# A change to a kernel

A Trainium2 kernel in raw Bass. Each change is traced through the code before it is run; then its result is given, and at the end why.

## The inputs

From the reference program:

~~~python
kernel_name = 'mk_decoder_preln_d4_seqx_r8_66ca7a'
~~~

The reference program's inputs, by name, type and shape:

~~~text
x: float32 [1, 1024, 128]
ctx_1024: float32 [1, 6404, 128]
mask_SxS_bc0: bool [1024, 1024]
mask_BxSxS2_if1: int32 [1, 1024, 6404]
mask_BxS2_bk0: bool [1, 6404]
mask_BxS2_if0: int32 [1, 6404]
L0_attn_Wq: float32 [128, 128]
L0_attn_Wk: float32 [32, 128]
L0_attn_Wv: float32 [32, 128]
L0_attn_Wp: float32 [128, 128]
L0_attn_q_gain: float32 [16]
L0_xattn_Wq: float32 [128, 128]
L0_xattn_Wk: float32 [128, 128]
L0_xattn_Wv: float32 [128, 128]
L0_xattn_hist_W: float32 [128, 256]
L0_xattn_hist_b: float32 [256]
L0_xattn_hist_ln_g: float32 [256]
L0_xattn_hist_ln_b: float32 [256]
L0_xattn_ctx_W1: float32 [256, 64]
L0_xattn_ctx_b1: float32 [64]
L0_xattn_ctx_W2: float32 [64, 1]
L0_xattn_ctx_b2: float32 [1]
L0_xattn_kg_W1: float32 [256, 128]
L0_xattn_kg_b1: float32 [128]
L0_xattn_kg_ln_g: float32 [128]
L0_xattn_kg_ln_b: float32 [128]
L0_xattn_kg_W2: float32 [128, 144]
L0_xattn_kg_b2: float32 [144]
L0_xattn_proj_W: float32 [128, 128]
L0_xattn_proj_b: float32 [128]
L0_ffn_Wg: float32 [128, 8]
L0_ffn_W1: float32 [8, 128, 256]
L0_ffn_W2: float32 [8, 256, 128]
L1_attn_time_decay: float32 [128]
L1_attn_time_first: float32 [128]
L1_attn_time_mix_k: float32 [1, 1, 128]
L1_attn_time_mix_v: float32 [1, 1, 128]
L1_attn_time_mix_r: float32 [1, 1, 128]
L1_attn_W_key: float32 [128, 128]
L1_attn_W_value: float32 [128, 128]
L1_attn_W_receptance: float32 [128, 128]
L1_attn_W_output: float32 [128, 128]
L1_xattn_Wq: float32 [128, 128]
L1_xattn_Wk: float32 [128, 128]
L1_xattn_Wv: float32 [128, 128]
L1_xattn_Wo: float32 [128, 128]
L1_xattn_bo: float32 [128]
L1_ffn_W1: float32 [128, 512]
L1_ffn_b1: float32 [512]
L1_ffn_W2: float32 [512, 128]
L1_ffn_b2: float32 [128]
L2_attn_w_qkv: float32 [384, 128]
L2_attn_w_out: float32 [128, 128]
L2_attn_b_out: float32 [128]
L2_attn_proj: float32 [8, 16, 128]
L2_xattn_q_w: float32 [128, 128]
L2_xattn_q_b: float32 [128]
L2_xattn_kv_w: float32 [128, 256]
L2_xattn_kv_b: float32 [256]
L2_xattn_proj_w: float32 [128, 128]
L2_xattn_proj_b: float32 [128]
L2_ffn_gate_w: bfloat16 [32, 128]
L2_ffn_bias: float32 [32]
L2_ffn_W1: bfloat16 [32, 128, 64]
L2_ffn_W3: bfloat16 [32, 128, 64]
L2_ffn_W2: bfloat16 [32, 64, 128]
L2_ffn_sw1: bfloat16 [64, 128]
L2_ffn_sw3: bfloat16 [64, 128]
L2_ffn_sw2: bfloat16 [128, 64]
L3_attn_Wq: float32 [4, 128, 128]
L3_attn_Wk: float32 [4, 128, 128]
L3_attn_Wv: float32 [4, 128, 128]
L3_attn_Wg: float32 [4, 128, 128]
L3_attn_Wo: float32 [4, 128, 128]
L3_attn_W1: float32 [4, 128, 256]
L3_attn_W2: float32 [4, 256, 128]
L3_attn_ln_scale: float32 [128]
L3_attn_ln_bias: float32 [128]
L3_attn_gn_scale: float32 [4, 128]
L3_attn_gn_bias: float32 [4, 128]
L3_xattn_Wk: float32 [128, 128]
L3_xattn_bk: float32 [128]
L3_xattn_Wv: float32 [128, 128]
L3_xattn_bv: float32 [128]
L3_xattn_Wq: float32 [128, 128]
L3_xattn_bq: float32 [128]
L3_xattn_Woff: float32 [80, 128]
L3_xattn_boff: float32 [80]
L3_xattn_Wo: float32 [128, 128]
L3_xattn_bo: float32 [128]
L3_ffn_W1: float32 [8, 128, 512]
L3_ffn_b1: float32 [8, 512]
L3_ffn_W2: float32 [8, 512, 128]
L3_ffn_b2: float32 [8, 128]
~~~

## The kernel

This version passes the check below. Parts that the changes do not touch are left out, as marked.

~~~python
from contextlib import ExitStack
import concourse.bass as bass
from concourse import mybir
P = 128
T = 1024
NT = T // P
D = 128
H = 16
HD = D // H
S = 6404
KT = (S + P - 1) // P
SP = KT * P
BANK = 512
# ... lines 14 to 75 left out
def setup(k, need):
# ... lines 77 to 81 left out
    with Stage(nc) as s:
# ... lines 83 to 111 left out
        def _(dve):
# ... lines 113 to 116 left out
            for rows in (slice(0, 64), slice(64, 128)):
                for cols in (slice(0, 64), slice(64, 128)):
                    nc.vector.tensor_scalar(k.split[rows, cols], k.ident[rows, rows], LOWER, None, ALU.mult).then_inc(zeroed, 1)
# ... lines 120 to 142 left out
        both = s.sb("both", [P, NT, 2])
# ... lines 144 to 207 left out
def row(k, name, n, at=0):
    return k.dram[name][at:at + n].partition_broadcast(P)
def project(k, srcT, tiles, w, n, dst, bias=None, act=None):
    nc = k.nc
    per = BANK // n
# ... lines 213 to 253 left out
def project_add(k, srcT, w, bias=None):
    nc = k.nc
    with Stage(nc) as s:
# ... lines 257 to 268 left out
        def _(dve):
            o = InOrder(dve, order)
            for b in range(2):
                part = k.x[:, 4 * b:4 * b + 4, :]
# ... lines 273 to 358 left out
def choice_ffn(k):
    nc, dr = k.nc, k.dram
    E, F = 8, 256
# ... lines 362 to 537 left out
def linear_attention(k):
    nc, dr = k.nc, k.dram
    HH, HW = 8, 16
    with Stage(nc) as s:
# ... lines 542 to 545 left out
        same = s.sb("same", [P, P])
# ... lines 547 to 576 left out
        with Stage(nc) as g:
# ... lines 578 to 587 left out
            scores = g.sem("scores")
            prod_ready = g.sem("prod_ready")
            sums = g.sem("sums")
# ... lines 591 to 593 left out
            def _(pe):
# ... lines 595 to 600 left out
                def score(h):
                    if h >= 1:
                        pe.wait_ge(prod_ready, h)
                    for t in range(NT):
                        last = nc.tensor.matmul(k.ps[:, 4 + t // 4, (t % 4) * P:(t % 4 + 1) * P],
                                                feat[:, h % 2, T + t * P:T + (t + 1) * P], feat[:, h % 2, t * P:(t + 1) * P],
                                                start=True, stop=True)
                    last.then_inc(scores, 1)
# ... lines 609 to 631 left out
            def _(dve):
# ... lines 633 to 642 left out
                def feature(h):
                    dve.wait_ge(powers, h + 1)
                    if h >= 2:
                        dve.wait_ge(scores, h - 1)
                    nc.vector.scalar_tensor_tensor(out=feat[:, h % 2, :], in0=both, scalar=0.0, in1=low[:],
                                                   op0=ALU.max, op1=ALU.add).then_inc(feat_ready, 1)
                def kept_within(h):
                    dve.wait_ge(scores, h + 1)
# ... lines 651 to 680 left out
def routed_ffn(k):
    nc, dr = k.nc, k.dram
    E, F, TOP = 32, 64, 4
    PLACES = 2 * (2 * 256) * TOP // E
    PAIRS = E // 2
    with Stage(nc) as s:
        gateT = s.sb("gateT", [2 * E, BANK])
        spread = s.sb("spread", [2 * E, PAIRS, P])
# ... lines 689 to 691 left out
        with Stage(nc) as g:
            raw = g.sb("raw", [P, 3, E * F], BF16)
            before = g.sb("before", [P, P])
            bias = g.sb("bias", [P, E])
            normalise(k, loads=[(raw[:, 0, :].rearrange("p (e f) -> p e f", e=E), dr["L2_ffn_W1"].rearrange("e d f -> d e f")),
                     (raw[:, 1, :].rearrange("p (e f) -> p e f", e=E), dr["L2_ffn_W3"].rearrange("e d f -> d e f")),
                     (raw[:, 2, :].rearrange("p (e d) -> p e d", d=D), dr["L2_ffn_W2"].rearrange("(q b) i d -> (b i) q d", b=2)),
                     (before[:], dr["c_before"]), (bias[:], row(k, "L2_ffn_bias", E)), (spread[0:E], dr["c_spread"]),
                     (spread[E:2 * E], dr["c_spread"])])
            scores = g.sb("scores", [P, NT, E])
# ... lines 702 to 723 left out
            def _(pe):
# ... lines 725 to 729 left out
                nc.tensor.matmul(k.ps[:, 1, 0:NT * E], before[:], sel[:].rearrange("p t e -> p (t e)"), start=True,
                                 stop=False, skip_group_check=True)
                for a in range(1, NT):
                    last = nc.tensor.matmul(k.ps[:, 1, a * E:NT * E], k.ones[:],
                                            sel[:, 0:NT - a, :].rearrange("p t e -> p (t e)"), start=False,
                                            stop=(a == NT - 1), skip_group_check=True)
# ... lines 736 to 741 left out
            def _(act):
                act.wait_ge(logits, 1)
                nc.scalar.activation(scores[:].rearrange("p t e -> p (t e)"), k.ps[:, 0, 0:NT * E], ACT.Sigmoid).then_inc(sig, 1)
            @block.vector
            def _(dve):
                o = InOrder(dve, order)
                dve.wait_ge(sig, 1)
                o.step(nc.vector.tensor_tensor(keys[:], scores[:], mid(bias[:], NT), ALU.add))
# ... lines 750 to 762 left out
                o.step(nc.vector.tensor_tensor(scores[:], scores[:], sel[:], ALU.mult))
                o.step(nc.vector.tensor_reduce(red[:], scores[:], AX.X, ALU.add))
                o.step(nc.vector.tensor_scalar(red[:], red[:], 1e-12, None, ALU.max))
                o.step(nc.vector.reciprocal(red[:], red[:]))
                o.step(nc.vector.tensor_tensor(scores[:], scores[:], bc(red[:], [P, NT, E]), ALU.mult))
                dve.wait_ge(counts, 1)
                o.step(nc.vector.tensor_scalar(eq[:].rearrange("p t e -> p (t e)"), k.ps[:, 1, 0:NT * E], float(PLACES), None, ALU.is_lt))
                nc.vector.tensor_tensor(sel[:], scores[:], eq[:], ALU.mult).then_inc(gate_ready, 1)
                dve.wait_ge(turned, 1)
                o.step(nc.vector.tensor_copy(gateT[:], k.ps[0:2 * E, 2, :]))
        with Stage(nc) as g:
# ... lines 774 to 786 left out
            def _(pe):
                def up_products(q):
# ... lines 789 to 801 left out
                    if q < PAIRS:
                        if q >= 1:
                            pe.wait_ge(hid_ready, q)
                        for b in range(2):
                            half = slice(b * E, b * E + E)
                            last = nc.tensor.matmul(k.ps[:, 4 + b, :], spread[half, q, :], gateT[half, :], start=True, stop=True)
                        last.then_inc(gates_up, 1)
                def down_product(q):
                    pe.wait_ge(hid_ready, q + 1)
                    for t in range(NT):
                        m = P if q < PAIRS else F
                        w = wc[:, q, :] if q < PAIRS else k.wT["L2_ffn_sw2"][:]
                        last = nc.tensor.matmul(k.ps[:, 6 + t // 4, (t % 4) * P:(t % 4 + 1) * P],
                                                hid[0:m, q % 2, t * P:(t + 1) * P], w, start=(q == 0 and t % 4 == 0), stop=(q == PAIRS),
                                                skip_group_check=True)
# ... lines 817 to 831 left out
            def _(dve):
# ... lines 833 to 846 left out
                for b in range(2):
                    part = k.x[:, 4 * b:4 * b + 4, :]
                    dve.wait_ge(used, PAIRS + 1)
                    o.step(nc.vector.tensor_tensor(part, part, k.ps[:, 6 + b, :].rearrange("p (t d) -> p t d", d=D), ALU.add))
# ... lines 851 to 859 left out
PAIRS = H // 2
# ... lines 861 to 866 left out
        rows = g.sb("rows", [P, KT, D])
# ... lines 868 to 917 left out
def context_sides(k, ctxT, wk, wv, bk, bv):
    nc = k.nc
    groups = [range(a, min(a + 4, KT)) for a in range(0, KT, 4)]
    with Stage(nc) as s:
        whole = s.sb("whole", [P, 3, BANK])
        rest = s.sb("rest", [P, 3, BANK])
        parts = s.sb("parts", [P, 3, 3, BANK], BF16)
# ... lines 925 to 953 left out
        def _(act):
            for g, ts in enumerate(groups):
# ... lines 956 to 960 left out
                nc.scalar.activation(whole[:, g % 3, 0:n], k.ps[:, g % 3, 0:n], ACT.Identity,
                                     bias=0.0 if bk is None else bk).then_inc(whole_ready, 1)
                nc.scalar.activation(parts[:, g % 3, 0, 0:n], k.ps[:, g % 3, 0:n], ACT.Identity,
                                     bias=0.0 if bk is None else bk).then_inc(high_ready, 1)
        @block.vector
        def _(dve):
            dve.wait_ge(ones_set, 2)
            for g, ts in enumerate(groups):
# ... lines 969 to 973 left out
                nc.vector.tensor_tensor(rest[:, g % 3, 0:n], whole[:, g % 3, 0:n], parts[:, g % 3, 0, 0:n], ALU.subtract).then_inc(rest_ready, 1)
# ... lines 975 to 978 left out
                for a in range(2):
                    dst = vall[:, :, a, ts[0]:ts[-1] + 1, a, 0:HD].rearrange("p h t d -> p t h d")
                    mine = src.rearrange("p t (h a) d -> p t h a d", a=2)[:, :, :, a, :]
                    if bv is None:
                        nc.vector.tensor_copy(dst, mine).then_inc(values_kept, 1)
                    else:
                        both = bv.rearrange("p (h a d) -> p h a d", a=2, d=HD)[:, :, a, :].unsqueeze(1).to_broadcast([P, len(ts), H // 2, HD])
                        nc.vector.tensor_tensor(dst, mine, both, ALU.add).then_inc(values_kept, 1)
# ... lines 987 to 1000 left out
        def _(sp):
            for g, ts in enumerate(groups):
# ... lines 1003 to 1006 left out
                if g in leave:
                    first, last = leave[g], ts[-1] + 1
                    sp.wait_ge(values_kept, 2 * (g + 1))
                    sp.wait_ge(strips_cleared, 8)
                    sp.dma_start(k.values_dram[:, :, first:last, :].rearrange("p h t d -> p h (t d)"),
                                 vall[:].rearrange("p h a t b d -> p (h a) t (b d)")[:, :, first:last, :].rearrange("p h t d -> p h (t d)")).then_inc(values_stored, 16)
# ... lines 1013 to 1015 left out
def end_row(k, masked):
    nc, dr = k.nc, k.dram
    full, rest = S // P, S % P
    with Stage(nc) as s:
# ... lines 1020 to 1028 left out
        def _(dve):
            nc.vector.memset(lost[:], 0).then_inc(zeroed, 1)
            dve.wait_ge(zeroed, 1)
            dve.wait_ge(loaded, 48 if masked is not None else 16)
            nc.vector.scalar_tensor_tensor(out=ends16[:], in0=lost[:], scalar=MINUS_INF, in1=ends[:], op0=ALU.mult, op1=ALU.min).then_inc(done, 1)
        @block.sync
        def _(sp):
            sp.dma_start(ends[:], dr["c_end_rows"]).then_inc(loaded, 16)
            if masked is not None:
# ... lines 1038 to 1043 left out
HALVES = 2 * PAIRS
TWO_ONES = 1.0 + 127 * 2.0 ** -16
CHUNKS = [(a, min(a + BANK, SP)) for a in range(0, SP, BANK)]
# ... lines 1047 to 1051 left out
EARLY = 24
def pieces():
    early = [c for c in range(len(CHUNKS)) if CHUNKS[c][1] <= EARLY * P]
    rest = [c for c in range(len(CHUNKS)) if c not in early]
    return [(m, c, a) for cs in (early, rest) for m in range(4) for c in cs for a in range(2)]
def both_of(h, first, last):
    return [[("piece", h, i), ("piece", h, i + 1)] for i in range(first, last, 2)]
def programme():
    n = len(pieces())
    out = [("queries", 0)] + [("piece", 0, i) for i in range(n)] + [("queries", 1)]
    out += [("piece", 1, i) for i in range(4)] + [("shifted", 0)] + [("piece", 1, i) for i in range(4, LEAD)]
    spread = []
    for h in range(HALVES):
        parts = both_of(h + 1, LEAD, n) if h + 1 < HALVES else []
        if h + 2 < HALVES:
# ... lines 1067 to 1073 stand in the diff
        for i in range(WEIGHS):
            late.setdefault((h * KT + min(2 * i + 1, KT - 1)) // 2 + 1, []).append(("weigh", h, i))
        late.setdefault(((h + 1) * KT - 1) // 2 + 2, []).append(("sums", h))
    for g in range(HALVES * KT // 2):
        out += [("scores", 2 * g)] + spread[2 * g] + late.pop(g, []) + spread[2 * g + 1]
    for g in sorted(late):
        out += late[g]
    return out
def cross(k, q, out, mask8=None, maskT=None):
    nc = k.nc
    half = pieces()
    slots = 6
    steps = programme()
    ring_at, last_piece = {}, {}
    for e in steps:
        if e[0] in ("piece", "queries", "shifted", "sums"):
            ring_at[e] = len(ring_at)
            if e[0] == "piece":
                last_piece[e[1], ring_at[e] % RING] = e
    with Stage(nc) as s:
        kturned = s.sb("kturned", [P, 2, SP], BF16)
        qstack = s.sb("qstack", [P, 3, 4, 2, SLOT], BF16)
        qturned = s.sb("qturned", [P, 3, BANK], BF16)
# ... lines 1097 to 1102 left out
        sums = s.sb("sums", [P, 2, BANK])
        inverse = s.sb("inverse", [P, 4, 2])
        junk = s.sb("junk", [P, RING, BANK], BF16)
        nothing = s.sb("nothing", [P, BANK], mybir.dt.uint8)
# ... lines 1107 to 1116 left out
        ring_filled = s.sem("ring_filled")
# ... lines 1118 to 1127 left out
        def ring(e):
            return k.ps[:, 5 + ring_at[e] % RING, :]
# ... lines 1130 to 1137 left out
        def _(sp):
            def keys(h, part):
                lo, hi = ((0, EARLY * P), (EARLY * P, SP))[part]
                for a in range(2):
                    row0 = 16 * (h % PAIRS) + 8 * a
                    for slot, which in enumerate((0, 0, 0, 1, 1, 2)):
                        at = a * SLOT + slot * HD
                        sp.dma_start(kturned[at:at + HD, h % 2, lo:hi],
                                     k.keys_dram[which, row0:row0 + HD, lo:hi]).then_inc(keys_loaded[h % 2][part], 16)
            def ends(h):
                for a in range(2):
                    sp.dma_start(kturned[a * SLOT + ONE:a * SLOT + ONE + 1, h, :].rearrange("p (t n) -> p t n", n=P),
                                 k.ends_dram.unsqueeze(0)).then_inc(ends_loaded[h], 16)
            def values(h):
                for first in range(2):
                    mine = slice(64 * first, 64 * first + 64)
                    for a in range(2):
                        rows = slice(64 * (a ^ first), 64 * (a ^ first) + 64)
                        sp.dma_start(vstack[rows, h % 2, first].rearrange("p t d -> p (t d)"),
                                     k.values_dram[mine, 2 * (h % PAIRS) + a].rearrange("p t d -> p (t d)")).then_inc(values_loaded[h % 2], 16)
# ... lines 1158 to 1164 left out
            for h in range(2, HALVES):
                sp.wait_ge(scores_filled, (h - 2) * KT + EARLY)
                keys(h, 0)
                if h == PAIRS + 1 and maskT is not None:
                    for a in range(0, KT, KEPT):
                        last = min(a + KEPT, KT)
                        sp.wait_ge(scores_filled, (PAIRS - 1) * KT + last)
                        sp.dma_start(maskT[:, a:last, :].rearrange("p t n -> p (t n)"),
# ... lines 1173 to 1178 left out
        def _(pool):
            o = InOrder(pool, pool_order)
            def stack(h):
                p, b = heads_and_queries(h)
                if h >= 3:
                    pool.wait_ge(ring_filled, ring_at["shifted", h - 3] + 1)
                src = q[:, 4 * b:4 * b + 4, 16 * p:16 * p + 16].rearrange("p t (a d) -> p t a d", a=2)
                def slot(i):
                    return qstack[:, h % 3, :, :, i * HD:(i + 1) * HD]
                o.step(nc.gpsimd.tensor_copy(slot(0), src))
                o.step(nc.gpsimd.tensor_tensor(left[:], src, slot(0), ALU.subtract))
                o.step(nc.gpsimd.tensor_copy(slot(1), left[:]))
                o.step(nc.gpsimd.tensor_tensor(left[:], left[:], slot(1), ALU.subtract))
                o.step(nc.gpsimd.tensor_copy(slot(2), left[:]))
                o.step(nc.gpsimd.tensor_copy(slot(3), slot(0)))
                o.step(nc.gpsimd.tensor_copy(slot(5), slot(0)))
                nc.gpsimd.tensor_copy(slot(4), slot(1)).then_inc(stack_ready, 1)
                pool.wait_ge(stack_ready, h + 1)
            pool.wait_ge(cleared, 5)
            for h in range(HALVES):
                stack(h)
        @block.tensor
        def _(pe):
            def piece(e):
                _, h, i = e
                m, c, a = half[i]
                if i == 0:
                    pe.wait_ge(keys_loaded[h % 2][0], 192 * (h // 2 + 1))
                    if h < 2:
                        pe.wait_ge(ends_loaded[h], 32)
                    read_wait(pe, ("queries", h))
                if CHUNKS[c][0] == EARLY * P and m == a == 0:
                    pe.wait_ge(keys_loaded[h % 2][1], 192 * (h // 2 + 1))
# ... lines 1212 to 1219 stand in the diff
                    pe.wait_ge(stack_ready, h + 1)
                else:
                    pe.wait_ge(shift_ready, h + 1)
                ring_wait(pe, e)
                for m in range(4):
                    last = nc.tensor.transpose(ring(e).bitcast(BF16)[:, m * P:(m + 1) * P],
                                               qstack[:, h % 3, m].rearrange("p a r -> p (a r)"), k.ident16[:])
                last.then_inc(ring_filled, 1)
            def masks(u):
                h, t = divmod(u, KT)
                if u >= 2:
                    pe.wait_ge(probs_ready, u - 1)
                if h == PAIRS and t % KEPT == 0:
# ... lines 1233 to 1240 stand in the diff
                    pe.wait_ge(probs_ready, u - 1)
                if t == 0:
                    read_wait(pe, ("shifted", h))
                for first in range(2):
                    for a in range(2):
                        rows = slice(a * SLOT, a * SLOT + ROWS)
                        to = slice(64 * (a ^ first), 64 * (a ^ first) + 64)
                        last = nc.tensor.matmul(k.ps[to, 2 * (u % 2) + first, :],
                                                kturned[rows, h % 2, t * P + 64 * first:t * P + 64 * first + 64],
                                                qturned[rows, h % 3, :], start=maskT is None, stop=True, skip_group_check=True)
                last.then_inc(scores_filled, 1)
            def weigh(e):
                _, h, i = e
# ... lines 1254 to 1259 left out
                for t in ts:
                    for first in range(2):
                        at = 32 * (2 * first + t % 2)
                        last = nc.tensor.matmul(k.ps[at:at + PAIR, 4, :], vstack[:, h % 2, first, t, :],
                                                probs[:, (h * KT + t) % slots, first, :],
                                                start=(t < 2), stop=(t >= KT - 2), skip_group_check=True)
                last.then_inc(weighed, 1)
            def add_up(e):
                h = e[1]
                pe.wait_ge(sums_taken, h + 1)
                pe.wait_ge(fold_loaded, 16)
                ring_wait(pe, e)
                for m in range(4):
                    last = nc.tensor.matmul(ring(e)[:, m * 32:m * 32 + PAIR], sums[:, h % 2, m * P:(m + 1) * P], fold[:],
                                            start=True, stop=True)
                last.then_inc(ring_filled, 1)
            pe.wait_ge(cleared, 5)
            for e in steps:
# ... lines 1278 to 1288 stand in the diff
                    add_up(e)
                else:
                    turned(e)
        @block.scalar
        def _(act):
            for e in steps:
                if e[0] == "scores":
                    for u in (e[1], e[1] + 1):
                        bank = 2 * (u % 2)
                        act.wait_ge(scores_filled, u + 1)
                        if u >= slots:
                            act.wait_ge(weighed, weighs_with(u - slots))
                        nc.scalar.activation(probs[:, u % slots].rearrange("p b n -> p (b n)"),
                                             k.ps[:, bank:bank + 2, :].rearrange("p b n -> p (b n)"), ACT.Exp,
                                             scale=(1.0 if maskT is None else 1.0 / STEP8)).then_inc(probs_ready, 1)
                elif e[0] in ("queries", "shifted"):
                    act.wait_ge(ring_filled, ring_at[e] + 1)
                    nc.scalar.copy(qturned[:, e[1] % 3, :], ring(e).bitcast(BF16)[:, 0:BANK]).then_inc(ring_free[ring_at[e] % RING], 1)
                elif e[0] == "weigh" and e[2] == WEIGHS - 1:
                    h = e[1]
                    act.wait_ge(weighed, WEIGHS * (h + 1))
                    if h >= 2:
                        act.wait_ge(ring_filled, ring_at["sums", h - 2] + 1)
                    nc.scalar.copy(sums[:, h % 2, :], k.ps[:, 4, :]).then_inc(sums_taken, 1)
        @block.vector
        def _(dve):
            o = InOrder(dve, dve_order)
            def piece(e):
                _, h, i = e
                b = h // PAIRS
                m, c, a = half[i]
                lo, hi = CHUNKS[c]
                at = ring_at[e]
                dve.wait_ge(ring_filled, at + 1)
                ring_wait(dve, e)
                lost = nothing[:, 0:hi - lo] if mask8 is None else mask8[:, 4 * b + m, lo:hi].bitcast(mybir.dt.uint8)
                nc.vector.tensor_tensor_reduce(junk[:, at % RING, 0:hi - lo], ring(e)[:, 0:hi - lo], lost, 1.0, -3.0e38,
                                               ALU.subtract, ALU.max, maxima[:, h % 2, 4 * a + m, c:c + 1]).then_inc(ring_free[at % RING], 1)
                if i == len(half) - 1:
                    for j in range(RING):
                        read_wait(dve, last_piece[h, j])
                    place_shift(h)
            def place_shift(h):
                o.step(nc.vector.tensor_reduce(shift[:], maxima[:, h % 2], AX.X, ALU.max, negate=True))
                parts = [qstack[:, h % 3, :, :, SHIFT + i].rearrange("p t a -> p a t") for i in range(3)]
                whole = shift[:].rearrange("p (a t) -> p a t", a=2)
                rest = shift_left[:].rearrange("p (a t) -> p a t", a=2)
                o.step(nc.vector.tensor_copy(parts[0], whole))
                o.step(nc.vector.tensor_tensor(rest, whole, parts[0], ALU.subtract))
# ... lines 1338 to 1340 left out
            def finish(e):
                p, b = heads_and_queries(e[1])
                dve.wait_ge(ring_filled, ring_at[e] + 1)
                if e[1]:
                    read_wait(dve, ("sums", e[1] - 1))
                acc = ring(e)[:, 0:P].rearrange("p (m r) -> p m r", m=4)[:, :, 0:PAIR].rearrange("p m (a r) -> p m a r", a=2)
# ... lines 1347 to 1349 left out
            nc.vector.memset(kturned[:, 0, :].bitcast(F32), TWO_ONES).then_inc(keys_cleared, 1)
# ... lines 1351 to 1356 left out
            nc.vector.memset(kturned[:, 1, :].bitcast(F32), TWO_ONES).then_inc(keys_cleared, 1)
            for e in steps:
                if e[0] == "piece":
                    piece(e)
                elif e[0] == "sums":
                    finish(e)
def masked_attention(k):
    nc, dr = k.nc, k.dram
    with Stage(nc) as s:
# ... lines 1366 to 1412 left out
        maskT = s.sb("maskT", [P, KT, BANK], BF16)
        mask_turned(k, mask8, maskT)
        cross(k, q, out, mask8, maskT)
        turn(k, out, outT)
        project_add(k, outT, k.wT["L1_xattn_Wo"][:], bo[:])
def mask_turned(k, mask8, maskT):
# ... lines 1419 to 1421 left out
    with Stage(nc) as s:
# ... lines 1423 to 1428 left out
        def place(i):
            b, m, cs = groups[i]
            return ((later if b else maskT)[:, cs[0]:cs[-1] + 1, m * P:(m + 1) * P],
# ... lines 1432 to 1484 left out
KV_HEADS = 4
# ... lines 1486 to 1491 left out
def causal_programme(lag):
    def chunks_of(h):
        return [("piece", h, m, c) for m in range(4) for c in range(h % 2 + 1)]
    queue = []
    for h in range(HALVES):
        mine = chunks_of(h + 2) if h + 2 < HALVES else []
        if h % 2 == 0 and h + 2 < HALVES:
            p = (h + 2) // 2
            mine = ([("keys", p // 2)] if p % 2 == 0 else []) + [("queries", p)] + mine
        if h and h + 1 < HALVES:
            mine.insert(1, ("shifted", h + 1))
        queue.append(mine)
# ... lines 1504 to 1506 left out
    late = {}
    for u, (h, t) in enumerate(units):
        if t % 2:
            late.setdefault(u + lag, []).append(("weigh", h, t // 2))
        if t == tiles_of(h % 2) - 1:
            late.setdefault(u + lag + 2, []).append(("sums", h))
    for u, (h, t) in enumerate(units):
        n = tiles_of(h % 2)
        cut = [-(-len(queue[h]) * (3 * t + j) // (3 * n)) for j in range(4)]
        out += [("score", h, t, 0)] + queue[h][cut[0]:cut[1]] + [("score", h, t, 1)] + queue[h][cut[1]:cut[2]]
        out += late.pop(u, []) + queue[h][cut[2]:cut[3]]
    for u in sorted(late):
        out += late[u]
    return out
def causal_attend(k, q, keys, values, later, out):
# ... lines 1522 to 1525 left out
    for e in steps:
        if e[0] in ("keys", "queries", "piece", "shifted", "sums"):
            ring_at[e] = len(ring_at)
        elif e[0] == "score" and e[3] == 0:
            unit_at[e[1:3]] = len(unit_at)
        elif e[0] == "weigh":
            weigh_at[e[1:]] = len(weigh_at)
    unit_list = list(unit_at)
    with Stage(nc) as s:
        qstack = s.sb("qstack", [P, NT, PAIRS, 2, SLOT], BF16)
        kstack = s.sb("kstack", [P, NT, KV_HEADS, 2, SLOT], BF16)
        qturned = s.sb("qturned", [P, PAIRS, T], BF16)
        kturned = s.sb("kturned", [P, KV_HEADS, T], BF16)
# ... lines 1539 to 1547 left out
        sums = s.sb("sums", [P, 2, BANK])
# ... lines 1549 to 1557 left out
        ring_filled = s.sem("ring_filled")
# ... lines 1559 to 1566 left out
        def ring(e):
            return k.ps[:, 4 + 2 * (ring_at[e] % 2):6 + 2 * (ring_at[e] % 2), :].rearrange("p a b -> p (a b)")
# ... lines 1569 to 1601 left out
        def _(pe):
            def turned(e, stack, first, last):
                for m, t in enumerate(range(first, last)):
                    done = nc.tensor.transpose(ring(e)[:, 0:BANK].bitcast(BF16)[:, m * P:(m + 1) * P],
                                               stack(t).rearrange("p a r -> p (a r)"), k.ident16[:])
                done.then_inc(ring_filled, 1)
            def piece(e):
                _, h, m, c = e
                p, b = divmod(h, 2)
                if m == 0 and c == 0:
                    read_wait(pe, ("queries", p))
                    if p % 2 == 0:
                        read_wait(pe, ("keys", p // 2))
                ring_wait(pe, e)
                t = 4 * b + m
                n = min((t + 1) * P - c * BANK, BANK)
                at_end = c == t // 4
                for a in range(2):
                    rows = slice(a * SLOT, a * SLOT + SHIFT)
                    last = nc.tensor.matmul(ring(e)[:, a * BANK:a * BANK + n], qturned[rows, p, t * P:(t + 1) * P],
                                            kturned[rows, p // 2, c * BANK:c * BANK + n], start=True, stop=not at_end,
                                            skip_group_check=True)
                if at_end:
                    for a in range(2):
                        last = nc.tensor.matmul(ring(e)[:, a * BANK + n - P:a * BANK + n], k.lower[:], hidden[:], start=False, stop=True,
                                                skip_group_check=True)
                last.then_inc(ring_filled, 1)
            def score(e):
                _, h, t, a = e
                p, b = divmod(h, 2)
                v = 2 * unit_at[h, t] + a
                if (t, a) == (0, 0):
                    read_wait(pe, ("shifted", h))
                if v >= 3:
                    pe.wait_ge(probs_ready, v - 2)
                q0 = first_column(b, t)
                masked = [m for m in range(4) if m == t - 4 * b or (b, t, m) == (0, 1, 0)]
                if a == 0:
                    nc.tensor.matmul(k.ps[:, v % 3, :], k.lower[:], qturned[:, p, 0:BANK], start=True, stop=True)
                rows = slice(a * SLOT, a * SLOT + ROWS)
                last = nc.tensor.matmul(k.ps[:, v % 3, q0:], kturned[rows, p // 2, t * P:(t + 1) * P],
                                        qturned[rows, p, b * BANK + q0:(b + 1) * BANK], start=True, stop=not masked,
                                        skip_group_check=True)
                for m in masked:
                    part = k.ps[:, v % 3, m * P:(m + 1) * P]
                    if m == t - 4 * b:
                        last = nc.tensor.matmul(part, hidden[:], k.lower[:], start=False, stop=True, skip_group_check=True)
                    else:
                        last = nc.tensor.matmul(part, k.lower[:], all_hidden[:], start=False, stop=True, skip_group_check=True)
                last.then_inc(scores_filled, 1)
            def weigh(e):
# ... lines 1653 to 1658 left out
                for t in (2 * i, 2 * i + 1):
                    q0 = first_column(b, t)
                    for a in range(2):
                        at = 32 * (2 * a + t % 2)
                        last = nc.tensor.matmul(k.ps[at:at + HD + 1, 3, q0:], vstack[:, p // 2, t, :],
                                                probs[:, unit_at[h, t] % slots, a, q0:],
                                                start=(t < 2), stop=(t >= n - 2), skip_group_check=True)
                last.then_inc(weighed, 1)
            def add_up(e):
# ... lines 1668 to 1670 left out
                for m in range(4):
                    last = nc.tensor.matmul(ring(e)[:, m * 32:m * 32 + 2 * (HD + 1)], sums[:, h % 2, m * P:(m + 1) * P], fold[:],
                                            start=True, stop=True)
                last.then_inc(ring_filled, 1)
# ... lines 1675 to 1680 left out
            for e in steps:
# ... lines 1682 to 1684 left out
                elif e[0] == "queries":
# ... lines 1686 to 1701 left out
        def _(act):
# ... lines 1703 to 1708 left out
            for e in steps:
                if e[0] in ("keys", "queries", "shifted"):
                    act.wait_ge(ring_filled, ring_at[e] + 1)
# ... lines 1712 to 1729 left out
                elif e[0] == "weigh" and e[2] == tiles_of(e[1] % 2) // 2 - 1:
                    h = e[1]
                    act.wait_ge(weighed, weigh_at[h, e[2]] + 1)
                    if h >= 2:
                        act.wait_ge(ring_filled, ring_at["sums", h - 2] + 1)
                    nc.scalar.copy(sums[:, h % 2, :], k.ps[:, 3, :]).then_inc(sums_taken, 1)
        @block.vector
        def _(dve):
            o = InOrder(dve, dve_order)
            def place_shift(h):
# ... lines 1740 to 1742 left out
                whole = shift[:].rearrange("p (a t) -> p a t", a=2)
# ... lines 1744 to 1749 left out
            def piece(e):
                _, h, m, c = e
                b = h % 2
                t = 4 * b + m
                n = min((t + 1) * P - c * BANK, BANK)
                dve.wait_ge(ring_filled, ring_at[e] + 1)
                dst = maxima[:, b, :, c].rearrange("p (a m) -> p a m", a=2)[:, :, m]
                nc.vector.tensor_reduce(dst, ring(e).rearrange("p (a n) -> p a n", a=2)[:, :, 0:n], AX.X,
                                        ALU.max).then_inc(ring_free[ring_at[e] % 2], 1)
                if (m, c) == (3, b):
                    read_wait(dve, ("piece", h, 3 if b else 2, 0))
                    read_wait(dve, e)
                    place_shift(h)
            def finish(e):
                p, b = divmod(e[1], 2)
                dve.wait_ge(ring_filled, ring_at[e] + 1)
# ... lines 1766 to 1795 left out
def quantise(k, src, dstT, scale):
    nc = k.nc
    with Stage(nc) as s:
        inv = s.sb("inv", [P, NT])
        whole = s.sb("whole", [P, NT, D])
# ... lines 1801 to 1806 left out
        def _(dve):
# ... lines 1808 to 1813 left out
            nc.vector.tensor_scalar(whole[:], whole[:], ROUND, -ROUND, ALU.add, ALU.add).then_inc(rounded, 1)
# ... lines 1815 to 1824 left out
def ternary_attention(k):
    nc, dr = k.nc, k.dram
    KVH = 4
    KVD = KVH * HD
    N = D + 2 * KVD
    names = [("Wq", D), ("Wk", KVD), ("Wv", KVD), ("Wp", D)]
    with Stage(nc) as s:
# ... lines 1832 to 1842 left out
        with Stage(nc) as g:
            rows = g.sb("rows", [P, 4, D])
# ... lines 1845 to 1850 left out
            spread = g.sem("spread")
# ... lines 1852 to 1856 left out
            def _(dve):
# ... lines 1858 to 1864 left out
                dve.wait_ge(spread, 1)
# ... lines 1866 to 1879 left out
            def _(pe):
                pe.wait_ge(summed, 1)
                nc.tensor.matmul(k.ps[:, 0, 0:4], k.ones[:], total[:], start=True, stop=True).then_inc(spread, 1)
# ... lines 1883 to 1889 left out
        with Stage(nc) as g:
# ... lines 1891 to 1912 left out
            def _(dve):
# ... lines 1914 to 1919 left out
                for i in range(2):
                    part = small[:, :, i * KVD:(i + 1) * KVD]
# ... lines 1922 to 1968 left out
def context_kernels(k, kern, beside):
# ... lines 1970 to 1972 left out
    with Stage(nc) as s:
        hist_w = s.sb("hist_w", [P, C])
        rows = s.sb("rows", [P, 3, C])
# ... lines 1976 to 2048 left out
        with Stage(nc) as g:
# ... lines 2050 to 2067 left out
            def _(pe):
                def turn_chunk(i):
                    lo, hi = chunks[i]
# ... lines 2071 to 2078 left out
                def widen(i):
                    lo, hi = chunks[i]
# ... lines 2081 to 2088 left out
                def narrow(i):
                    lo, hi = chunks[i]
# ... lines 2091 to 2104 left out
            def _(act):
                for p in range(len(parts) + 2):
                    if p < len(parts):
                        ts = parts[p]
                        act.wait_ge(shifted, p + 1)
                        part = eh[:, ts[0]:ts[-1] + 1, :]
                        nc.scalar.activation(part, part, ACT.Gelu).then_inc(gelu, 1)
                    for i in of_part(p):
                        lo, hi = chunks[i]
                        act.wait_ge(turned, 2 * i + 2)
                        nc.scalar.copy(ehT[:, 1, lo:hi], k.ps[:, 2 * (i % 2) + 1, 0:hi - lo]).then_inc(high_kept, 1)
                    for i in of_part(p - 1):
                        lo, hi = chunks[i]
# ... lines 2118 to 2120 left out
                        nc.scalar.activation(hid[:, i % 2, 0:hi - lo], k.ps[0:F, 4 + i % 3, 0:hi - lo], ACT.Gelu, bias=b1[:, 0:1]).then_inc(hid_ready, 1)
            @block.vector
            def _(dve):
                for p in range(len(parts) + 1):
                    if p < len(parts):
# ... lines 2126 to 2130 left out
                        part = eh[:, ts[0]:ts[-1] + 1, :]
                        nc.vector.tensor_tensor(part, part, mid(rows[:, 2, :], len(ts)), ALU.add).then_inc(shifted, 1)
                    for i in of_part(p - 1):
                        lo, hi = chunks[i]
                        dve.wait_ge(turned, 2 * i + 1)
                        nc.vector.tensor_copy(ehT[:, 0, lo:hi], k.ps[:, 2 * (i % 2), 0:hi - lo]).then_inc(low_kept, 1)
# ... lines 2137 to 2231 left out
ROWS_IN, ROWS_OUT = 32, 30
# ... lines 2233 to 2237 left out
def convolved_attention(k):
    nc, dr = k.nc, k.dram
    n = "L0_xattn_"
    with Stage(nc) as s:
# ... lines 2242 to 2257 left out
        with Stage(nc) as g:
# ... lines 2259 to 2264 left out
            split = g.sem("split")
# ... lines 2266 to 2278 left out
            def _(dve):
                o = InOrder(dve, order)
                for i, (src, parts) in enumerate(((qT, qparts), (kT, kparts))):
                    dve.wait_ge(product, i + 1)
                    made = k.ps[:, 2 * i:2 * i + 2, :].rearrange("p a b -> p (a b)")
                    if i == 0:
# ... lines 2285 to 2289 left out
                        whole = flat[:]
# ... lines 2291 to 2298 left out
                    nc.vector.tensor_copy(parts[:, 2], src[:]).then_inc(split, 1)
# ... lines 2300 to 2305 left out
            def _(sp):
                sp.wait_ge(split, 1)
                sp.dma_start(k.parts_dram[0].rearrange("j p t -> p j t"), qparts[:].rearrange("p j b r -> p j (b r)")).then_inc(stored[0], 16)
                sp.wait_ge(split, 2)
                sp.dma_start(k.parts_dram[1, :, :, 0:T].rearrange("j p t -> p j t"), kparts[:]).then_inc(stored[1], 16)
        def load_stacks(sp):
            for i, (stack, wide, use) in enumerate(((qstack, QW, (0, 1, 2, 0, 1, 0)), (kstack, T, (0, 0, 0, 1, 1, 2)))):
                sp.wait_ge(stored[i], 16)
                for slot, part in enumerate(use):
                    for odd in range(2):
                        first = 64 * odd + slot * HD
                        sp.dma_start(stack[first:first + HD],
                                     k.parts_dram[i, part, :, 0:wide].rearrange("(h o d) t -> o d h t", o=2, d=HD)[odd]).then_inc(loaded, 16)
# ... lines 2319 to 2342 left out
def planes(k, qstack, kstack, v, kern, shifts, out, loaded):
# ... lines 2344 to 2347 left out
    with Stage(nc) as s:
        bands = s.sb("bands", [P, H, 3, ROWS_IN])
        spread = s.sb("spread", [P, H, 3, ROWS_IN])
# ... lines 2351 to 2363 left out
        scores = s.sem("scores")
# ... lines 2365 to 2386 left out
        def _(sp):
            sp.wait_ge(cleared, 4)
            for win in range(WINDOWS):
# ... lines 2390 to 2400 left out
                for i in range(blocks_of(win)):
                    first = max(at + ROWS_OUT * i - 1, 0)
                    skip = first - (at + ROWS_OUT * i - 1)
                    n = min(32 - skip, T - first)
                    sp.dma_start(keep[32 * i + skip:32 * i + skip + n, par, :], rows_of(first, [[T, n]])).then_inc(masks_loaded[par], 16)
        def score_at(pe, u, i):
# ... lines 2407 to 2415 left out
            last.then_inc(scores, 1)
# ... lines 2417 to 2509 left out
        def _(act):
            def raise_to(u, i, b):
# ... lines 2512 to 2514 left out
                part = power[:, u % 2, i, b * BANK:(b + 1) * BANK]
                nc.scalar.activation(part, part, ACT.Exp, bias=bias[:, u % 2, 1, i:i + 1], scale=1.0 / TINY).then_inc(powers, 1)
# ... lines 2517 to 2552 left out
        def _(dve):
            o = InOrder(dve, order)
            def keep_some(u, i):
# ... lines 2556 to 2559 left out
                dve.wait_ge(scores, 4 * u + i + 1)
# ... lines 2561 to 2621 left out
        self.at = {}
    def add(self, *name):
        assert name not in self.at
        self.at[name] = len(self.at) + 1
# ... lines 2626 to 2632 left out
HN = H * NEAR
# ... lines 2634 to 2701 left out
def layers_and_samples(k):
# ... lines 2703 to 2709 left out
    with Stage(nc) as s:
# ... lines 2711 to 2762 left out
        X = s.sb("X", [P, CHUNK, D])
# ... lines 2764 to 2766 left out
        both = s.sb("both", [P, CHUNK, 2])
# ... lines 2768 to 2801 left out
        score = s.sb("score", [P, HN])
# ... lines 2803 to 2815 left out
        spread = s.sem("spread")
# ... lines 2817 to 2834 left out
        def _(pe):
# ... lines 2836 to 2846 left out
            def chain(c):
                for i in range(LAYERS):
# ... lines 2849 to 2874 left out
                    def scores(two):
# ... lines 2876 to 2982 left out
            nc.tensor.matmul(k.ps[:, 5, 0:1], k.ones[:], few[:, 0:1], start=True, stop=True).then_inc(spread, 1)
# ... lines 2984 to 2995 left out
        def _(act):
# ... lines 2997 to 3023 left out
            def post(t):
                act.wait_ge(vector_done, by_dve("shifted", t))
                nc.scalar.activation(score[:], score[:], ACT.Exp).then_inc(scalar_done, 1)
# ... lines 3027 to 3049 left out
        def _(dve):
# ... lines 3051 to 3069 left out
            def retention(c, i):
                mine = [X[:, j, :] for j in range(CHUNK)]
                centre(mine, hb, stats, both, var, dev, inv, by_act("dev1", c, i), CHUNK).then_inc(vector_done, 1)
# ... lines 3073 to 3102 left out
                def gathered_heads(j):
                    mine = slice(j * P, (j + 1) * P)
# ... lines 3105 to 3109 left out
                    nc.vector.tensor_tensor(sq[:, mine], rawT[:, mine], rawT[:, mine], ALU.mult).then_inc(vector_done, 1)
# ... lines 3111 to 3135 left out
                centre(mine, hb, stats, both, var, dev, inv, by_act("dev3", c, i), CHUNK).then_inc(vector_done, 1)
# ... lines 3137 to 3174 left out
            def post(t):
# ... lines 3176 to 3199 left out
                mine = k.x[:, t, :]
# ... lines 3201 to 3203 left out
            def prepare(half):
                mine = [k.x[:, CHUNK * half + j, :] for j in range(CHUNK)]
                centre(mine, hb, stats, both, var, dev, inv, by_act("dev5", half), CHUNK).then_inc(vector_done, 1)
# ... lines 3207 to 3264 left out
            dve.wait_ge(spread, 1)
# ... lines 3266 to 3279 left out
def deformable_lines(k, loads, first_mask, last_mask, loaded):
# ... lines 3281 to 3283 left out
    with Stage(nc) as g:
# ... lines 3285 to 3303 left out
        with Stage(nc) as f:
# ... lines 3305 to 3336 left out
            def _(sp):
# ... lines 3338 to 3344 left out
                def part(r, a):
# ... lines 3346 to 3361 left out
        k.split = k.sb("split", [P, P], BF16)
        k.iota = k.sb("iota", [P, P])
        k.ones = k.sb("ones", [P, P])
        k.ps = k.ctx.enter_context(nc.psum_tensor("ps", [P, NBANK, BANK], F32))
        k.table_dram = nc.dram_tensor("table", (SP, H * 4 * HD), F32, kind="Internal").ap()
        k.parts_dram = nc.dram_tensor("parts", (2, 3, P, WINDOWS * 4 * ROWS_IN), BF16, kind="Internal").ap()
# ... lines 3368 to 3393 left out
        both = np.stack([np.cos(ang), np.sin(ang)]).astype(f)
# ... lines 3395 to 3431 left out
~~~

## The check

Each version is built for the chip and then run in the instruction-level simulator with its race detector on. The run must end, and the outputs must be finite and agree with the reference within bounds. A version can fail by a data race, a semaphore race, a deadlock, NaN or inf, wrong values, a read of memory that it has not written, or a refusal by the build. The simulator fills memory that was never written with NaN and refuses most reads of bytes that still belong to an earlier tile.

## Change 1, to the kernel above

~~~diff
--- before.py
+++ after.py
@@ -1067,7 +1067,7 @@
             parts += [[("queries", h + 2)]] + both_of(h + 2, 0, 4) + [[("shifted", h + 1)]] + both_of(h + 2, 4, LEAD)
         elif h + 1 < HALVES:
             parts += [[("shifted", h + 1)]]
-        cut = [-(-len(parts) * min(t, KT - 2) // (KT - 2)) for t in range(KT + 1)]
+        cut = [-(-len(parts) * t // KT) for t in range(KT + 1)]
         spread += [[e for part in parts[cut[t]:cut[t + 1]] for e in part] for t in range(KT)]
     late = {}
     for h in range(HALVES):
@@ -1212,8 +1212,10 @@
                 ring_wait(pe, e)
                 lo, hi = CHUNKS[c]
                 rows = slice(a * SLOT, a * SLOT + SHIFT)
-                nc.tensor.matmul(ring(e)[:, 0:hi - lo], qturned[rows, h % 3, m * P:(m + 1) * P], kturned[rows, h % 2, lo:hi],
-                                 start=True, stop=True).then_inc(ring_filled, 1)
+                for part in (slice(0, 64), slice(64, 128)):
+                    last = nc.tensor.matmul(ring(e)[part, 0:hi - lo], qturned[rows, h % 3, m * P + part.start:m * P + part.stop],
+                                            kturned[rows, h % 2, lo:hi], start=True, stop=True, skip_group_check=True)
+                last.then_inc(ring_filled, 1)
             def turned(e):
                 _, h = e
                 if e[0] == "queries":
@@ -1233,8 +1235,9 @@
                     pe.wait_ge(masks_loaded[t // KEPT], 16)
                 for first in range(2):
                     mine = slice(64 * first, 64 * first + 64)
-                    nc.tensor.matmul(k.ps[:, 2 * (u % 2) + first, :], k.split[mine, :], maskT[mine, t, :],
-                                     start=True, stop=False, skip_group_check=True)
+                    for to in (slice(0, 64), slice(64, 128)):
+                        nc.tensor.matmul(k.ps[to, 2 * (u % 2) + first, :], k.split[mine, to], maskT[mine, t, :],
+                                         start=True, stop=False, skip_group_check=True)
             def score(u):
                 h, t = divmod(u, KT)
                 if maskT is None and u >= 2:
@@ -1278,11 +1281,10 @@
                 if e[0] == "piece":
                     piece(e)
                 elif e[0] == "scores":
-                    if maskT is not None:
-                        masks(e[1])
-                        masks(e[1] + 1)
-                    score(e[1])
-                    score(e[1] + 1)
+                    for u in (e[1], e[1] + 1):
+                        if maskT is not None:
+                            masks(u)
+                        score(u)
                 elif e[0] == "weigh":
                     weigh(e)
                 elif e[0] == "sums":
~~~

### Trace

1. The diff, hunk by hunk.
 - `cut` in `programme` spreads the parts over all KT tiles instead of the first KT-2. It touches the order of `steps`, and so `ring_at` and the ring banks 5 up.
 - `piece` splits one 128-column matmul into two with 64 output partitions each, still with one `ring_filled` increment.
 - `masks` splits each 128-row product into two of 64 over `k.split[mine, to]`, in banks 0 to 3.
 - The dispatch becomes masks(u), score(u), masks(u+1), score(u+1).

2. Numbers for the programme. KT = ceil(6404/128) = 51 and SP = 6528, so CHUNKS has 13 entries and `pieces()` has 4·13·2 = 104. HALVES is 16. Units number 816 in 408 groups. KT is odd, so for even h the last unit (t=50) shares a group with tile 0 of head h+1.

3. Is `shifted` of h+1 still issued before score(h+1, 0)? The group emits `[("scores", 2 * g)] + spread[2 * g] + late.pop(g, []) + spread[2 * g + 1]`. For h=0, group 25 scores units 50 and 51, and only then emits spread[50]. Unit 51 runs `read_wait(pe, ("shifted", h))` on the in-order PE queue, so a `shifted` inside spread[50] would hang. The old cut left spread[49] and spread[50] empty; the new one can fill spread[50].

4. By hand for a general h up to 13: the list holds (104-LEAD)/2 pairs, one queries, two pairs, one shifted and (LEAD-4)/2 pairs, 54 in all. cut[49] = ceil(51.88) = 52, cut[50] = ceil(52.94) = 53, cut[51] = 54. So spread[50] gets exactly parts[53]. That is a pair of pieces of head h+2 whenever LEAD exceeds 4, and `shifted` then sits at index 52 or lower, in spread[49] or earlier. Pieces of head h+2 are not needed by unit 51.

5. The tail case h=14: h+2 is not below HALVES, so `parts += [[("shifted", h + 1)]]` makes `shifted` the last entry. The length is L = 53 - LEAD/2. cut[50] = ceil(L - L/51), which equals L for every L below 51. With LEAD=6, L=50, cut[49] = ceil(48.04) = 49 and cut[50] = 50, so shifted(15) falls in spread[49], global index 714+49 = 763. Group 381 emits it, before group 382 scores 764 and 765. Only LEAD=4 would give L=51 and put it in spread[50]. LEAD is assigned in a line left out. The printed `range(4, LEAD)` and `both_of(h + 2, 4, LEAD)` would both be empty for 4, so the printed lines point to a larger LEAD. For h=15 the list is empty and every cut is 0.

6. Do the other engines stay in step? ScalarE and VectorE walk the same `steps`. At group 381 ScalarE does exp for 762 and 763, then the `shifted` copy, then exp for 764. PE at score(765) needs that copy, which lies earlier in ScalarE's queue. PE's `shifted` waits for `shift_ready`, which `place_shift` leads to after the last piece, and that piece lies earlier in the list. No cycle appears.

7. Does later placement break a buffer's reuse? keys(h+2, 0) waits for `(h - 2) * KT + EARLY` in terms of its own h; a later piece only finds it more surely loaded. The copy for queries(h+2) overwrites slot (h-1)%3 of `qturned`. ScalarE waits for its `ring_filled`, issued after all scores of h-1; the Trainium skill's tensor engine page says matmuls start and complete in program order. `ring_free` counts follow `ring_at`, recomputed from the same steps, so its users still alternate through the ring's waits. These close.

8. The split pieces. Part 0 writes partitions 0-63 from qturned columns m·128 to m·128+63, part 1 partitions 64-127 from the next 64. Together this is the old product. Both read `rows`, starting at a·SLOT, with the same `kturned` operand. Each has start=True: the Trainium skill's PSUM page puts the clear at the bank times the quadrants written, so part 1 clears quadrants 2-3 and spares part 0. Only the second increments `ring_filled`; in-order completion covers the first. VectorE then reads all 128 partitions. `ring_wait(pe, e)` precedes both writes.

9. The split masks. `split` was written in four 64×64 quadrants, each `k.ident[rows, rows]` times LOWER, so `split[mine, to]` is a scaled identity for every pair. Each output half receives maskT[mine, t, :], as before. Operands start at partition 0 or 64 on both sides, which is legal tiling. Each half's start=True sets bits on its own quadrants, and the two start=False scores of that bank add onto partitions 0-63 and 64-127 once each.

10. May two row tiles now write one bank and quadrant together? For u the order in (row, column) tiles is bank A: (0,0), (0,64); bank B: (64,0), (64,64); then scores A: (0,0), (64,64); B: (0,64), (64,0). Score A at (64,64) hits partitions 64-127 of A, last written by the mask at (0,64). It uses the PE tile of the mask at (64,64), which was issued after that mask, so it follows both. Score B at (0,64) hits what the mask at (64,64) wrote, and is issued after the score that already queued behind that mask on the same tile. The last, (64,0) into B's lower half, has the same row tile as its mask. The skill's in-order completion supports this too.

11. The interleaved dispatch. masks(2g) waits `probs_ready` 2g-1, and masks(2g+1) waits 2g, i.e. exp of unit 2g-1, whose score lies in the previous group. Banks of u and u+1 differ. With u=408 (h=8, t=0) the mask reload waits for `scores_filled` 357+last, at most 408, which score(407) reaches in group 203. masks(u) is still before score(u), so the count still covers the maskT reads.

12. Weighing: values are unchanged, semaphore counts are unchanged, and the programme keeps each dependency before its use. The riskiest access is score(765) reading qturned after shifted(15), closed by cut[50] = L for any LEAD above 4. The remaining doubt is the unseen LEAD and the row-tile sharing of step 10. The forecast is a pass.

Verdict before the run: it passes the check (chance of passing: 85 in 100).

### Result

The version failed with a data race.

~~~text
PsumBankConflict: PSUM bank conflict (core 0): PE WRITE(ps) and the earlier PE WRITE(ps) both use PSUM bank 0, partitions 64-95, and nothing orders them: the earlier instruction is PE instruction #8565 and engine PE is only synchronized with PE instructions through #8557. PSUM collision: two Tensor Engine matmuls from different row tiles (stationary operands at SBUF partitions 0 and 64, tiling mode 64x64) write the same PSUM bank quadrant (partitions 64-127 and 64-127) without ordering. The PE array runs different row tiles of one tiling mode concurrently; on trn2 this is NRT error 1004 (PSUM_COLLISION) at 4 or more fp32 columns per matmul and silently wrong sums at 1-2 columns.
Prior Instruction I-17933 :  PE Matmult out=[dt.float32@ps_set+262144:[[4096, 64], [1, 512]]] in=[dt.bfloat16@maskT_1_set:[[26112, 64], [1, 512]], dt.bfloat16@split_set+64:[[128, 64], [1, 64]]] start_tensor_calc=True stop_tensor_calc=False tile_size=(64, 64) tile_position=(0, 64) 
Current Instruction I-17938 :  PE Matmult out=[dt.float32@ps_set+262144:[[4096, 64], [1, 512]]] in=[dt.bfloat16@qturned_2_set+98304:[[1536, 52], [1, 512]], dt.bfloat16@kturned_2_set+835584:[[13056, 52], [1, 64]]] start_tensor_calc=False stop_tensor_calc=True tile_size=(64, 64) tile_position=(64, 64) 
~~~

## Trying a fix

The earlier write is `masks` with first=0 and `to` 64-127: `split+64`, tile (0, 64), bank 0. The current write is `score` with first=0, a=1: `qturned` offset 98304 = 64·1536, `kturned` offset 835584 = 64·13056, tile (64, 64), same quadrants. Step 10 orders them through the mask at (64, 64), but that mask writes bank 1 and supplies no synchronisation here. Before the change the mask was 128 columns wide, another tiling mode than the 64x64 score; the `for to` loop put both in one mode with different row tiles. A repair can restore the different modes, or add a wait or an explicit drain. Row tiles cannot simply be matched: the mask's is `first`, the score's is `a`. The whole-width mask is the proven form. The two halves of a split piece share one row tile, and `ring_wait` covers the reuse of their bank, so they stay.

~~~diff
--- before.py
+++ after.py
@@ -1236,7 +1236,6 @@
                 for first in range(2):
                     mine = slice(64 * first, 64 * first + 64)
-                    for to in (slice(0, 64), slice(64, 128)):
-                        nc.tensor.matmul(k.ps[to, 2 * (u % 2) + first, :], k.split[mine, to], maskT[mine, t, :],
-                                         start=True, stop=False, skip_group_check=True)
+                    nc.tensor.matmul(k.ps[:, 2 * (u % 2) + first, :], k.split[mine, :], maskT[mine, t, :],
+                                     start=True, stop=False, skip_group_check=True)
             def score(u):
                 h, t = divmod(u, KT)
~~~

The mask is again a 64x128 tile and the score a 64x64 one, the pairing that passed before the change, so the reported conflict should go. The interleaved dispatch now puts score(u) directly behind masks(u), without masks(u + 1) between them; the mode still changes there. Split pieces, ring waits and all semaphore counts stay. The later `cut` and the unseen LEAD are the remaining risks, and both look small. Chance of passing: 88 in 100.

The patched version passed the check.

The run confirms that the whole-width mask closes the conflict and that interleaved dispatch, split pieces and the later `cut` pass beside it; none was run alone, and the patched version was not run on a chip. It cures the fault by restoring the mode difference, and gives up the narrow masks. A semaphore wait in `score` on the last mask's completion would be another place to mend; it needs an increment in `masks` and was not run.

## Why change 1 failed

Row tiles of one tiling mode run concurrently, and software must order their writes to one bank and quadrant: the message and the PSUM page both say so. Bank 1 has the same crossing: the mask at (64, 64), then the score at (0, 64), both on partitions 64-127.

On a chip the PSUM page gives error 1004 at four or more fp32 columns; here there are 512. Whether the writes overlap in a given run was not tested.

The trace in hindsight. Step 10 went wrong. It listed the right tiles, then closed the question with "It uses the PE tile of the mask at (64,64), which was issued after that mask, so it follows both." Being queued behind a mask on its own tile does not order the score against a mask on another row tile. The chain for score B at (0,64) fails in the same way. Its appeal to "in-order completion" fails as well. The tensor engine page has tiles start about 4 ns apart and overlap, so finishing in order does not keep writes from coinciding.

Step 9 called the 64-row starts "legal tiling", which is true but left unasked whether the new masks share the scores' tiling mode. The printed code pointed to the answer: six slots of `HD` rows make the score deeper than 32 rows, and its output is 64 partitions. `SLOT` and `ROWS` are set in lines left out; the message shows 52 rows in a 64x64 tile.

Step 12 ranked `qturned` as the riskiest access and left the row-tile sharing as a remaining doubt, without tracing it further. The counts in steps 4 and 5 recompute correctly for the LEAD values considered.

To carry over. When a matmul is cut so that its tile shape equals that of another write to its PSUM bank, list the row tile of every write to each bank and quadrant. Two writes to one bank and quadrant from different row tiles of one mode need a real ordering, and program order on the TensorE queue does not count as one.
